# Starting the MLP weight loads and the last residual store across the attention-to-MLP boundary, with shared SBUF buffers

A Trainium2 kernel in raw Bass, reviewed for correctness before it was run.

## The reference

~~~python
import numpy as np
import jax
import jax.numpy as jnp
def _softmax(x, axis=-1):
    return jax.nn.softmax(x, axis=axis)
def _gelu(x):
    return jax.nn.gelu(x, approximate=True)
def _silu(x):
    return jax.nn.silu(x)
def _sigmoid(x):
    return jax.nn.sigmoid(x)
def _layernorm(x, axis=-1, eps=1e-05):
    m = jnp.mean(x, axis=axis, keepdims=True)
    v = jnp.var(x, axis=axis, keepdims=True)
    return (x - m) / jnp.sqrt(v + eps)
def _scatter_add(tgt, idx, src, axis=0):
    return tgt.at[idx].add(src)
def _segment_sum(src, seg, n):
    return jax.ops.segment_sum(src, seg, n)
kernel_name = 'mk_cond_seq_d1_seqx_r2_43efc5'
def setup_inputs(seed: int=0):
    np.random.seed(seed)
    _w = jnp.asarray
    def _rec_inputs():
        import jax
        import jax.numpy as jnp
        _rk = jax.random.key(seed)
        x = 7.22e-05 + 1 * jax.random.normal(jax.random.fold_in(_rk, 1), (8, 512, 512), jnp.float32)
        _lenS = 512 - jax.random.randint(jax.random.fold_in(_rk, 7), (8,), 0, max(1, 512 // 4) + 1, jnp.int32)
        _lenS2 = 512 - jax.random.randint(jax.random.fold_in(_rk, 8), (8,), 0, max(1, 512 // 4) + 1, jnp.int32)
        cond_1024 = 0.0061147 + 1.02565 * jax.random.normal(jax.random.fold_in(_rk, 11), (8, 512), jnp.float32)
        return (x, cond_1024)
    x, cond_1024 = _rec_inputs()
    def _L0_cond_setup():
        import jax, jax.numpy as jnp
        import numpy as np
        D = 512
        H = 16
        HKV = 4
        HD = D // H
        REP = H // HKV
        DFF = 2048
        B, N = (4, 1024)
        EPS = 1e-05
        WSCALE = 0.02
        def _ln(x):
            m = jnp.mean(x, axis=-1, keepdims=True)
            v = jnp.mean(jnp.square(x - m), axis=-1, keepdims=True)
            return (x - m) * jax.lax.rsqrt(v + EPS)
        def _gqa_attn(h, wq, wk, wv, wo):
            b, n, d = h.shape
            q = (h @ wq.T).reshape(b, n, HKV, REP, HD)
            k = (h @ wk.T).reshape(b, n, HKV, HD)
            v = (h @ wv.T).reshape(b, n, HKV, HD)
            scores = jnp.einsum('bqgrh,bkgh->bgrqk', q, k) * (1.0 / np.sqrt(HD))
            a = jax.nn.softmax(scores, axis=-1)
            out = jnp.einsum('bgrqk,bkgh->bqgrh', a, v).reshape(b, n, d)
            return out @ wo.T
        def _mlp(h, w1, b1, w2, b2):
            h = jax.nn.gelu(h @ w1.T + b1, approximate=False)
            return h @ w2.T + b2
        key = jax.random.key(seed)
        ks = jax.random.split(key, 10)
        return {'x': jax.random.normal(ks[0], (B, N, D), jnp.float32), 'c': jax.random.normal(ks[1], (B, D), jnp.float32), 'wq': jax.random.normal(ks[2], (D, D), jnp.float32) * WSCALE, 'wk': jax.random.normal(ks[3], (HKV * HD, D), jnp.float32) * WSCALE, 'wv': jax.random.normal(ks[4], (HKV * HD, D), jnp.float32) * WSCALE, 'wo': jax.random.normal(ks[5], (D, D), jnp.float32) * WSCALE, 'w1': jax.random.normal(ks[6], (DFF, D), jnp.float32) * WSCALE, 'b1': jnp.zeros((DFF,), jnp.float32), 'w2': jax.random.normal(ks[7], (D, DFF), jnp.float32) * WSCALE, 'b2': jnp.zeros((D,), jnp.float32), 'wc': jax.random.normal(ks[8], (6 * D, D), jnp.float32) * WSCALE, 'bc': jnp.zeros((6 * D,), jnp.float32)}
    _L0_cond_all = _L0_cond_setup()
    _L0_cond_in = {k: v for k, v in _L0_cond_all.items() if k in ('wq', 'wk', 'wv', 'wo', 'w1', 'b1', 'w2', 'b2', 'wc', 'bc')}
    del _L0_cond_all
    return {'x': x, 'cond_1024': cond_1024, 'L0_cond_wq': _L0_cond_in['wq'], 'L0_cond_wk': _L0_cond_in['wk'], 'L0_cond_wv': _L0_cond_in['wv'], 'L0_cond_wo': _L0_cond_in['wo'], 'L0_cond_w1': _L0_cond_in['w1'], 'L0_cond_b1': _L0_cond_in['b1'], 'L0_cond_w2': _L0_cond_in['w2'], 'L0_cond_b2': _L0_cond_in['b2'], 'L0_cond_wc': _L0_cond_in['wc'], 'L0_cond_bc': _L0_cond_in['bc']}
def reference(x, cond_1024, L0_cond_wq, L0_cond_wk, L0_cond_wv, L0_cond_wo, L0_cond_w1, L0_cond_b1, L0_cond_w2, L0_cond_b2, L0_cond_wc, L0_cond_bc):
    import jax
    import jax.numpy as jnp
    def _L0_cond_ref(x, c, wq, wk, wv, wo, w1, b1, w2, b2, wc, bc):
        import jax, jax.numpy as jnp
        import numpy as np
        D = 512
        H = 16
        HKV = 4
        HD = D // H
        REP = H // HKV
        DFF = 2048
        B, N = (4, 1024)
        EPS = 1e-05
        WSCALE = 0.02
        def _ln(x):
            m = jnp.mean(x, axis=-1, keepdims=True)
            v = jnp.mean(jnp.square(x - m), axis=-1, keepdims=True)
            return (x - m) * jax.lax.rsqrt(v + EPS)
        def _gqa_attn(h, wq, wk, wv, wo):
            b, n, d = h.shape
            q = (h @ wq.T).reshape(b, n, HKV, REP, HD)
            k = (h @ wk.T).reshape(b, n, HKV, HD)
            v = (h @ wv.T).reshape(b, n, HKV, HD)
            scores = jnp.einsum('bqgrh,bkgh->bgrqk', q, k) * (1.0 / np.sqrt(HD))
            a = jax.nn.softmax(scores, axis=-1)
            out = jnp.einsum('bgrqk,bkgh->bqgrh', a, v).reshape(b, n, d)
            return out @ wo.T
        def _mlp(h, w1, b1, w2, b2):
            h = jax.nn.gelu(h @ w1.T + b1, approximate=False)
            return h @ w2.T + b2
        cond = jax.nn.silu(c) @ wc.T + bc
        sh1, sc1, g1, sh2, sc2, g2 = jnp.split(cond, 6, axis=-1)
        sh1, sc1, g1 = (sh1[:, None], sc1[:, None], g1[:, None])
        sh2, sc2, g2 = (sh2[:, None], sc2[:, None], g2[:, None])
        h = _ln(x) * (1.0 + sc1) + sh1
        x = x + g1 * _gqa_attn(h, wq, wk, wv, wo)
        h = _ln(x) * (1.0 + sc2) + sh2
        x = x + g2 * _mlp(h, w1, b1, w2, b2)
        return x
    x = _L0_cond_ref(x, cond_1024, L0_cond_wq, L0_cond_wk, L0_cond_wv, L0_cond_wo, L0_cond_w1, L0_cond_b1, L0_cond_w2, L0_cond_b2, L0_cond_wc, L0_cond_bc)
    return x
_drawn_inputs = setup_inputs
def setup_inputs(seed=0):
    import zlib
    import numpy as np
    out = dict(_drawn_inputs(seed))
    spreads = {'L0_cond_b1': (0.0, 0.542), 'L0_cond_b2': (0.0, 0.31), 'L0_cond_bc': (0.0, 0.1)}
    factors = {'L0_cond_wq': 8.0, 'L0_cond_wk': 8.0, 'L0_cond_wv': 2.97, 'L0_cond_wo': 3.152}
    for name, (base, spread) in spreads.items():
        noise = np.random.default_rng([zlib.crc32(name.encode()), seed]).standard_normal(out[name].shape)
        drawn = base * np.exp(spread * noise) if base else spread * noise
        out[name] = jnp.asarray(drawn.astype(out[name].dtype))
    for name, factor in factors.items():
        out[name] = (out[name] * factor).astype(out[name].dtype)
    return out
~~~

## The kernel before

This version passed the check below.

Parts that the change does not touch are left out, as marked.

~~~python
import concourse.bass as bass
from concourse import mybir
from contextlib import ExitStack
P = 128
B, N, D = 8, 512, 512
HKV, R, HD = 4, 4, 32
DFF = 2048
TT = N // P
KD = D // P
NJ = DFF // P
NC = 6 * KD
SH1, SC1, G1, SH2, SC2, G2 = (i * KD for i in range(6))
EPS = 1e-5
SCORE_SCALE = 1.0 / float(HD) ** 0.5
STACK = 3 * HD
SHIFT = STACK + 2
FILL = {(0, 0): ["VT", "Q2"], (0, 3): ["Q3"], (1, 0): ["O0"], (1, 1): ["O1"], (1, 2): ["O2"], (1, 3): ["T0", "T1", "O3"],
        (2, 0): ["T2", "T3"], (2, 1): ["K"], (2, 2): ["Q0"], (2, 3): ["Q1"], (3, 3): ["V"]}
ROWS_IN_SLOT = [6, 6, 4, 0]
FIRST_ROW = [sum(ROWS_IN_SLOT[:i]) for i in range(TT)]
TAKER = {"T": "act", "V": "act", "K": "dve", "Q": "dve", "O": "dve"}
def fill(g, kt, has_last, has_next):
    return [n for n in FILL.get((g, kt), [])
            if (has_last or n[0] != "O") and (has_next or n not in ("K", "Q0", "Q1", "V"))]
class Units:
# ... lines 26 to 32 left out
    def taken(self, name):
        who = TAKER[name[0]]
        mine = [n for n in self.order if TAKER[n[0]] == who]
        return self.base[who] + (mine.index(name) + 1)
    def after(self):
        return {k: self.base[k] + n for k, n in sizes(self.order).items()}
def sizes(order):
# ... lines 40 to 54 left out
ROWS = R * TT
def row_no(b, g, i):
    return b * (HKV * (ROWS + 1)) + (g * (ROWS + 1) + i)
def layer_kernel(nc, x, cond, wq, wk, wv, wo, w1, b1, w2, b2, wc, bc, out):
    f32, f32r = mybir.dt.float32, mybir.dt.float32r
    ALU, ACT, AX = mybir.AluOpType, mybir.ActivationFunctionType, mybir.AxisListType
    x1_dram = nc.dram_tensor("x1_scratch", (B, N, D), f32, kind="Internal").ap()
    gate_dram = nc.dram_tensor("gate_scratch", (B, 2, D), f32, kind="Internal").ap()
    def seq_dram(t, b):
        return t[bass.ds(b, 1), :, :].rearrange("a (t p) d -> p (a t) d", p=P)
    def as_f32(ap):
        return ap.bitcast(f32)
    with ExitStack() as ctx:
        def sb(stack, name, shape, dt=f32):
            return stack.enter_context(nc.sbuf_tensor(name, shape, dt))
        def ps(stack, name, shape, dt=f32):
            return stack.enter_context(nc.psum_tensor(name, shape, dt))
        def sem(name):
            return ctx.enter_context(nc.semaphore(name))
        ident = sb(ctx, "ident", [P, P])
        cond_cols = sb(ctx, "cond_cols", [P, B, NC])
        bias_cols = sb(ctx, "bias_cols", [P, NC + NJ])
        neg_half = sb(ctx, "neg_half", [P, TT])
        xa = sb(ctx, "xa", [P, TT, D])
        stats = sb(ctx, "stats", [P, TT, 6])
        mean_var = sb(ctx, "mean_var", [P, TT, 2])
        var_eps = sb(ctx, "var_eps", [P, TT])
        rstd = sb(ctx, "rstd", [P, TT])
        shift_col = sb(ctx, "shift_col", [P, TT])
        cond_now = sb(ctx, "cond_now", [P, NC])
        h_full = [sb(ctx, f"h_full{i}", [P, N]) for i in range(2)]
        h = [sb(ctx, f"h{i}", [P, KD, N], f32r) for i in range(2)]
        norm_bufs = (xa, stats, mean_var, var_eps, rstd, shift_col, cond_now, h_full, h)
        attn_ctx = ExitStack()
        with attn_ctx:
            wq_t = [sb(attn_ctx, f"wq_t{i}", [P, KD, D], f32r) for i in range(2)]
            wk_t = [sb(attn_ctx, f"wk_t{i}", [P, KD, P], f32r) for i in range(2)]
            wv_t = [sb(attn_ctx, f"wv_t{i}", [P, KD, P], f32r) for i in range(2)]
            wo_t = [sb(attn_ctx, f"wo_t{i}", [P, KD, D], f32r) for i in range(2)]
            prologue(nc, f32, f32r, ALU, ACT, sb, ps, sem, ident, cond_cols, bias_cols, neg_half,
                     wq_t, wk_t, wv_t, wo_t, cond, wq, wk, wv, wo, b1, wc, bc, gate_dram)
            attention(nc, f32, f32r, ALU, ACT, AX, sb, ps, sem, as_f32, seq_dram, ident, cond_cols, neg_half, norm_bufs,
                      wq_t, wk_t, wv_t, wo_t, x, x1_dram, gate_dram)
        mlp(nc, f32, f32r, ALU, ACT, sb, ps, sem, as_f32, seq_dram, ident, cond_cols, bias_cols, neg_half, norm_bufs,
            w1, w2, b2, x1_dram, gate_dram, out)
def prologue(nc, f32, f32r, ALU, ACT, sb, ps, sem, ident, cond_cols, bias_cols, neg_half,
             wq_t, wk_t, wv_t, wo_t, cond, wq, wk, wv, wo, b1, wc, bc, gate_dram):
    with ExitStack() as st:
        c_row = sb(st, "c_row", [B, D])
        silu_row = sb(st, "silu_row", [B, D])
        silu_t = sb(st, "silu_t", [P, KD, B])
        bias_rows = sb(st, "bias_rows", [NC + NJ, P])
        wc_in = sb(st, "wc_in", [P, NC, D])
        wc_turned = [sb(st, f"wc_turned{i}", [P, KD, P]) for i in range(4)]
        gate_rows = sb(st, "gate_rows", [B, 2, D])
        attn_in = {"q": sb(st, "wq_in", [P, KD, D]), "k": sb(st, "wk_in", [P, 1, D]),
                   "v": sb(st, "wv_in", [P, 1, D]), "o": sb(st, "wo_in", [P, KD, D])}
# ... lines 112 to 131 left out
        with nc.Block() as block:
            @block.sync
            def _(sp):
# ... lines 135 to 137 left out
                for n, w in (("q", wq), ("k", wk), ("v", wv), ("o", wo)):
                    sp.dma_start(attn_in[n][:, :, :], w.rearrange("(o p) i -> p o i", p=P)).then_inc(w_loaded[n], 16)
                for i in range(6):
                    sp.dma_start(wc_in[:, KD * i:KD * i + KD, :],
                                 wc[D * i:D * i + D, :].rearrange("(o p) i -> p o i", p=P)).then_inc(wc_loaded[i], 16)
                sp.wait_ge(gates_taken, 2)
                sp.dma_start(gate_dram, gate_rows[:, :, :]).then_inc(gates_stored, 16)
                sp.wait_ge(gates_stored, 16)
            @block.gpsimd
            def _(pool):
                nc.gpsimd.memset(ident[:, :], 0.0).then_inc(ident_zero, 1)
                pool.wait_ge(ident_zero, 1)
                nc.gpsimd.affine_select(out=ident[:, :], in_=ident[:, :], compare_op=ALU.not_equal, fill=1.0,
                                        base=0, pattern=[[-1, P]], channel_multiplier=1).then_inc(ident_ready, 1)
                nc.gpsimd.memset(neg_half[:, :], -0.5).then_inc(ident_zero, 1)
            @block.scalar
            def _(act):
                act.wait_ge(c_loaded, 16)
                nc.scalar.activation(silu_row[:, :], c_row[:, :], ACT.Silu).then_inc(silu_done, 1)
                for u in range(len(w_units)):
                    act.wait_ge(w_turned, u + 1)
                    nc.scalar.activation(unit_dst(u, 0), w_bank[u % 2][:, :], ACT.Copy).then_inc(w_hi, 1)
                for j in range(0, NC, 2):
# ... lines 161 to 192 left out
            def _(pe):
# ... lines 194 to 201 left out
                nc.tensor.transpose(small_bank[:, 0:NC + NJ], bias_rows[:, :],
                                    ident[0:NC + NJ, 0:NC + NJ]).then_inc(bias_turned, 1)
                for u, (which, kt) in enumerate(w_units):
                    pe.wait_ge(w_loaded[which], 16)
                    if u >= 2:
                        pe.wait_ge(w_split, u - 1)
                    for i in range(KD):
                        src = (attn_in[which][:, i, kt * P:kt * P + P] if which in "qo"
                               else attn_in[which][:, 0, i * P:i * P + P])
                        last = nc.tensor.transpose(w_bank[u % 2][:, i * P:i * P + P], src, ident[:, :])
                    last.then_inc(w_turned, 1)
                for j in range(NC + 1):
                    if j < NC:
# ... lines 215 to 223 left out
                        pe.wait_ge(wc_taken[i % 2], i // 2 + 1)
                        for kt in range(KD):
                            last = nc.tensor.matmul(cond_bank[:, i, :], wc_turned[i % 4][:, kt, :], silu_t[:, kt, :],
                                                    start=(kt == 0), stop=(kt == KD - 1))
                        last.then_inc(cond_done, 1)
                pe.wait_ge(cond_ready, NC)
                pe.wait_ge(w_split, len(w_units))
                for i, j0 in enumerate((G1, G2)):
                    for kt in range(KD):
                        last = nc.tensor.transpose(w_bank[i][0:B, kt * P:kt * P + P], cond_cols[:, :, j0 + kt],
                                                   ident[:, :])
                    last.then_inc(gates_turned, 1)
def attention(nc, f32, f32r, ALU, ACT, AX, sb, ps, sem, as_f32, seq_dram, ident, cond_cols, neg_half, norm_bufs,
              wq_t, wk_t, wv_t, wo_t, x, x1_dram, gate_dram):
    xa, stats, mean_var, var_eps, rstd, shift_col, cond_now, h_full, h = norm_bufs
    with ExitStack() as st:
        k_part = [sb(st, f"k_part{i}", [P, N], f32r) for i in range(2)]
        q_part = [[sb(st, f"q_part{s}{i}", [P, N], f32r) for i in range(2)] for s in range(2)]
        v_full = sb(st, "v_full", [P, N])
        v = sb(st, "v", [P, TT, P])
        k_stack = sb(st, "k_stack", [P, HKV, N], f32r)
        q_stack = sb(st, "q_stack", [P, HKV, R, N], f32r)
        neg_max = sb(st, "neg_max", [P, 2, ROWS])
        max_row = [sb(st, f"max_row{i}", [ROWS, P], f32r) for i in range(2)]
        probs = [sb(st, f"probs{i}", [P, R, N]) for i in range(TT)]
        probs_sum = sb(st, "probs_sum", [P, R, N])
        ones = sb(st, "ones", [P, HD])
        inverse = sb(st, "inverse", [P, N])
        refined = sb(st, "refined", [P, N])
        attn_raw = sb(st, "attn_raw", [P, N])
        attn_full = sb(st, "attn_full", [P, N])
        attn = [sb(st, f"attn{i}", [P, HKV, N], f32r) for i in range(2)]
        gated = [sb(st, f"gated{i}", [P, D]) for i in range(2)]
        resid = sb(st, "resid", [P, TT, D])
        gate_now = sb(st, "gate_now", [P, D])
        key_bank = [ps(st, f"key_bank{i}", [P, N]) for i in range(2)]
        row_bank = [ps(st, f"row_bank{i}", [P, N]) for i in range(2)]
        proj_bank = [ps(st, f"proj_bank{i}", [P, N]) for i in range(2)]
        pv_bank = ps(st, "pv_bank", [P, N])
        sum_bank = ps(st, "sum_bank", [P, N])
        proj_ready = sem("proj_ready")
        proj_taken = {"act": sem("proj_taken_act"), "dve": sem("proj_taken_dve")}
        row_ready, row_taken = sem("row_ready"), sem("row_taken")
        consts_ready = sem("consts_ready")
        x_loaded, stats_done, moments_done, eps_added = sem("x_loaded"), sem("stats_done"), sem("moments_done"), sem("eps_added")
        rstd_ready, shift_ready, normed, cond_copied = sem("rstd_ready"), sem("shift_ready"), sem("normed"), sem("cond_copied")
        h_hi, h_split, k_hi, q_hi = sem("h_hi"), sem("h_split"), sem("k_hi"), sem("q_hi")
        k_stacked = [sem(f"k_stacked{g}") for g in range(HKV)]
        q_stacked = [[sem(f"q_stacked{i}{r}") for r in range(R)] for i in range(2)]
        max_hi, max_stacked = sem("max_hi"), sem("max_stacked")
        keys_scored, exp_done, pv_done, pv_copied = sem("keys_scored"), sem("exp_done"), sem("pv_done"), sem("pv_copied")
        added, sums_ready, log_done, inverse_ready = sem("added"), sem("sums_ready"), sem("log_done"), sem("inverse_ready")
        sums_taken, refined_done, attn_scaled = sem("sums_taken"), sem("refined_done"), sem("attn_scaled")
        attn_hi, attn_split = sem("attn_hi"), sem("attn_split")
        gate_loaded, resid_loaded, x1_added, x1_stored = sem("gate_loaded"), sem("resid_loaded"), sem("x1_added"), sem("x1_stored")
        STACKED = 3 * 16
        def group_no(b, g):
            return b * HKV + g
        def tile_no(b, g, kt):
            return b * (HKV * TT) + (g * TT + kt)
        def exps_no(b, g, kt):
            return b * (HKV * TT * R) + (g * TT + kt) * R
        def queries_stacked(b, g):
            return b * (HKV // 2 * STACKED) + (g // 2 + 1) * STACKED
        def rowed(b, g, has_next):
            if g + 1 < HKV:
                return b, g + 1
            return (b + 1, 0) if has_next else None
        def sequences(eng, before, sequence, after):
            before()
            sequence(0, False, True)
# ... lines 295 to 298 left out
        with nc.Block() as block:
            @block.sync
            def _(sp):
                def load_x(src, b):
                    sp.dma_start(xa[:, :, :], seq_dram(src, b)).then_inc(x_loaded, 16)
                def load_resid(b):
                    sp.dma_start(gate_now[:, :], gate_dram[bass.ds(b, 1), 0, :].partition_broadcast(P)
                                 .rearrange("p a d -> p (a d)")).then_inc(gate_loaded, 16)
                    sp.dma_start(resid[:, :, :], seq_dram(x, b)).then_inc(resid_loaded, 16)
                def store_x1(b):
                    sp.wait_ge(x1_added, b * TT + TT)
                    sp.dma_start(seq_dram(x1_dram, b), resid[:, :, :]).then_inc(x1_stored, 16)
                    sp.wait_ge(x1_stored, b * 16 + 16)
                def stack_k(g):
                    for row, part in ((0, 0), (1, 0), (2, 1)):
                        sp.dma_start(as_f32(k_stack[HD * row:HD * row + HD, g, :]),
                                     as_f32(k_part[part][HD * g:HD * g + HD, :])).then_inc(k_stacked[g], 16)
                def stack_q(u, g, heads=range(R)):
                    if 0 in heads:
                        sp.wait_ge(proj_taken["dve"], u.taken(f"Q{g}"))
                    for r in heads:
                        for row, part in ((0, 0), (1, 1), (2, 0)):
                            sp.dma_start(as_f32(q_stack[HD * row:HD * row + HD, g, r, :]),
                                         as_f32(q_part[g % 2][part][HD * r:HD * r + HD, :])).then_inc(q_stacked[g % 2][r], 16)
                def stack_max(b, g):
                    sp.wait_ge(row_taken, row_no(b, g, ROWS) + 1)
                    for part in range(2):
                        row = as_f32(q_stack[STACK + part:STACK + part + 1, g, :, :])
                        sp.dma_start(row.rearrange("o r n -> o (r n)"), as_f32(max_row[part][:, :])).then_inc(max_stacked, 16)
                def before():
                    u = before_units()
                    load_x(x, 0)
# ... lines 331 to 336 left out
                def sequence(b, has_last, has_next):
                    u = seq_units(b, has_last, has_next)
                    if has_last:
                        sp.wait_ge(keys_scored, exps_no(b, 0, 0))
                        stack_k(HKV - 1)
                    if has_next:
                        load_x(x, b + 1)
                    else:
                        load_x(x1_dram, 0)
                    stack_q(u, 2)
                    stack_max(b, 1)
                    stack_q(u, 3)
                    stack_max(b, 2)
                    if has_last:
                        store_x1(b - 1)
                    load_resid(b)
                    if has_next:
                        sp.wait_ge(proj_taken["dve"], u.taken("K"))
                        stack_k(0)
                        stack_k(1)
                    stack_max(b, 3)
                    if has_next:
                        stack_q(u, 0)
                        stack_q(u, 1)
                        stack_k(2)
                        stack_max(b + 1, 0)
                sequences(sp, before, sequence, store_x1)
            @block.gpsimd
            def _(pool):
                def rstd_of(b):
                    pool.wait_ge(eps_added, b + 1)
                    nc.gpsimd.tensor_tensor(rstd[:, :], var_eps[:, :], neg_half[:, :], ALU.pow).then_inc(rstd_ready, 1)
                def add_probs(b, g, kt):
                    pool.wait_ge(exp_done, exps_no(b, g, kt) + R)
                    if kt > 1:
                        pool.wait_ge(added, group_no(b, g) * (TT - 1) + (kt - 1))
                    first_in = probs[0] if kt == 1 else probs_sum
                    nc.gpsimd.tensor_tensor(probs_sum[:, :, :], first_in[:, :, :], probs[kt][:, :, :],
                                            ALU.add).then_inc(added, 1)
                def add_resid(b, tt, u):
                    if tt == 0:
                        pool.wait_ge(resid_loaded, b * 16 + 16)
                    pool.wait_ge(proj_taken["dve"], u.taken(f"O{tt}"))
                    nc.gpsimd.tensor_tensor(resid[:, tt, :], resid[:, tt, :], gated[tt % 2][:, :],
                                            ALU.add).then_inc(x1_added, 1)
                def before():
                    nc.gpsimd.memset(as_f32(k_stack[STACK:SHIFT, :, :]), 1.0).then_inc(consts_ready, 1)
                    pool.wait_ge(consts_ready, 1)
                    nc.gpsimd.memset(ones[:, :], 1.0).then_inc(consts_ready, 1)
                    rstd_of(0)
                def sequence(b, has_last, has_next):
                    u = seq_units(b, has_last, has_next)
                    for g in range(HKV):
# ... lines 390 to 397 left out
                        if g == 0:
                            rstd_of(b + 1)
                def after(b):
                    for tt in range(TT):
                        add_resid(b, tt, after_units())
                sequences(pool, before, sequence, after)
            @block.scalar
            def _(act):
# ... lines 406 to 423 left out
                def k_high(b, u, is_first=False):
                    act.wait_ge(proj_ready, u.ready("K"))
                    if not is_first:
                        act.wait_ge(k_stacked[HKV - 1], b * STACKED)
                    nc.scalar.activation(k_part[0][:, :], proj_bank[u.bank("K")][:, :], ACT.Copy).then_inc(k_hi, 1)
                def q_high(b, g, u, is_first=False):
                    act.wait_ge(proj_ready, u.ready(f"Q{g}"))
                    if not (is_first and g < 2):
                        for r in range(R):
                            act.wait_ge(q_stacked[g % 2][r], queries_stacked(b, g) - STACKED)
                    nc.scalar.activation(q_part[g % 2][0][:, :], proj_bank[u.bank(f"Q{g}")][:, :], ACT.Copy,
                                         scale=SCORE_SCALE).then_inc(q_hi, 1)
# ... lines 436 to 469 left out
                def attn_high(b, g):
                    act.wait_ge(attn_scaled, group_no(b, g) + 1)
                    nc.scalar.activation(attn[0][:, g, :], attn_full[:, :], ACT.Copy).then_inc(attn_hi, 1)
                def before():
                    u = before_units()
                    nc.scalar.preload_act_table_set("natural_log_exp_and_others")
# ... lines 476 to 481 left out
                    max_high(0, 0, is_first=True)
                def slot(b, g, kt, u, has_last, has_next):
                    prev = (b, g - 1) if g > 0 else (b - 1, HKV - 1) if has_last else None
                    first_group = (g == 1 and not has_last)
# ... lines 486 to 503 left out
                    for name in fill(g, kt, has_last, has_next):
# ... lines 505 to 515 left out
                        elif name[0] == "Q":
                            q_high(b if name in ("Q2", "Q3") else b + 1, int(name[1]), u)
                def sequence(b, has_last, has_next):
                    u = seq_units(b, has_last, has_next)
                    for g in range(HKV):
                        for kt in range(TT):
                            slot(b, g, kt, u, has_last, has_next)
                def after(b):
                    copy_pv(b, HKV - 1)
                    invert(b, HKV - 1)
# ... lines 526 to 528 left out
            def _(dve):
# ... lines 530 to 560 left out
                def row_max(b, g, i):
                    dve.wait_ge(row_ready, row_no(b, g, i) + 1)
                    nc.vector.tensor_reduce(out=neg_max[:, g % 2, i:i + 1], in_=row_bank[(g + i) % 2][:, :], op=ALU.max,
                                            axis=AX.X, negate=True).then_inc(row_taken, 1)
                def max_low(b, g):
                    dve.wait_ge(max_hi, group_no(b, g) + 1)
                    nc.vector.tensor_tensor(max_row[1][:, :], row_bank[g % 2][0:ROWS, 0:P],
                                            as_f32(max_row[0][:, :]), ALU.subtract).then_inc(row_taken, 1)
                def refine(b, g):
                    n = group_no(b, g) + 1
# ... lines 571 to 627 left out
                def norm_ahead(b, g, kt):
# ... lines 629 to 636 left out
                    if (g, kt) == (1, 1):
                        shift_of(b + 1)
                def slot(b, g, kt, u, has_last, has_next):
                    prev = (b, g - 1) if g > 0 else (b - 1, HKV - 1) if has_last else None
                    to_row = [(*rowed(b, g, has_next), i) for i in range(FIRST_ROW[kt], FIRST_ROW[kt] + ROWS_IN_SLOT[kt])
# ... lines 642 to 663 left out
                    if g == HKV - 1 and not has_next and kt > 0:
                        add_probs(b, g, kt)
                def sequence(b, has_last, has_next):
                    u = seq_units(b, has_last, has_next)
                    for g in range(HKV):
                        for kt in range(TT):
                            slot(b, g, kt, u, has_last, has_next)
                def after(b):
                    refine(b, HKV - 1)
                    divide(b, HKV - 1)
# ... lines 674 to 678 left out
            def _(pe):
# ... lines 680 to 733 left out
                def rows(b, g, i):
                    if i == 0:
                        pe.wait_ge(k_stacked[g], b * STACKED + STACKED)
                    if i % TT == 0:
                        pe.wait_ge(q_stacked[g % 2][i // TT], queries_stacked(b, g))
                    if not (isinstance(b, int) and b == 0 and g == 0 and i < 2):
                        pe.wait_ge(row_taken, row_no(b, g, i) - 1)
# ... lines 741 to 743 left out
                def turn_max(b, g):
                    pe.wait_ge(row_taken, row_no(b, g, ROWS))
                    nc.tensor.transpose(row_bank[g % 2][0:ROWS, 0:P], neg_max[:, g % 2, :], ident[:, :]).then_inc(row_ready, 1)
                def scores(b, g, kt, r, has_last):
                    if kt == 0 and r == 0:
# ... lines 749 to 761 left out
                def sums(b, g, is_first=False):
# ... lines 763 to 768 left out
                    last.then_inc(sums_ready, 1)
                def before():
                    u = before_units()
                    for kt in range(KD):
# ... lines 773 to 784 left out
                def do(name, half, b, u):
# ... lines 786 to 795 left out
                    else:
                        project_out(b - 1, int(name[1]), u, half)
                def slot(b, g, kt, u, has_last, has_next):
                    prev = (b, g - 1) if g > 0 else (b - 1, HKV - 1) if has_last else None
                    parts = [(name, half) for name in fill(g, kt, has_last, has_next)
# ... lines 801 to 829 left out
                    some_rows(len(to_row))
                def sequence(b, has_last, has_next):
                    u = seq_units(b, has_last, has_next)
                    for g in range(HKV):
                        for kt in range(TT):
                            slot(b, g, kt, u, has_last, has_next)
                def after(b):
                    u = after_units()
                    values(b, HKV - 1, TT - 1)
                    for tt in range(2):
                        out_part(b, tt, u, range(HKV - 1))
                    sums(b, HKV - 1)
                    for tt in range(2):
                        out_part(b, tt, u, range(HKV - 1, HKV))
                    for tt in range(2, TT):
                        out_part(b, tt, u, range(HKV))
                sequences(pe, before, sequence, after)
def mlp(nc, f32, f32r, ALU, ACT, sb, ps, sem, as_f32, seq_dram, ident, cond_cols, bias_cols, neg_half, norm_bufs,
        w1, w2, b2, x1_dram, gate_dram, out):
    xb, stats, mean_var, var_eps, rstd, shift_col, cond_now, h_full, h = norm_bufs
    RING = 3
    with ExitStack() as st:
        w1_t = [sb(st, f"w1_t{i}", [P, KD, DFF], f32r) for i in range(2)]
        w2_t = [sb(st, f"w2_t{i}", [P, NJ, D], f32r) for i in range(2)]
        w1_in = [sb(st, f"w1_in{i}", [P, D]) for i in range(RING)]
        w2_in = [sb(st, f"w2_in{i}", [P, KD, P]) for i in range(RING)]
        gelu_full = [sb(st, f"gelu_full{i}", [P, N]) for i in range(2)]
        hidden = [[sb(st, f"hidden{s}{i}", [P, N], f32r) for i in range(2)] for s in range(2)]
        resid = sb(st, "resid2", [P, TT, D])
        y = sb(st, "y", [P, TT, D])
        gate_now = sb(st, "gate_now2", [P, D])
        b2_rows = sb(st, "b2_rows", [P, D])
        acc = [ps(st, f"acc{i}", [P, D]) for i in range(TT)]
        up = [ps(st, f"up{i}", [P, N]) for i in range(2)]
        turn = [ps(st, f"turn{i}", [P, N]) for i in range(2)]
        w_loaded = [sem(f"w_ring{i}") for i in range(RING)]
        x_loaded, stats_done, moments_done, eps_added = sem("x_loaded2"), sem("stats_done2"), sem("moments_done2"), sem("eps_added2")
        rstd_ready, shift_ready, normed, cond_copied = sem("rstd_ready2"), sem("shift_ready2"), sem("normed2"), sem("cond_copied2")
        turned, turn_free, h_ready, h_hi, h_split = sem("turned"), sem("turn_free"), sem("h_ready2"), sem("h_hi2"), sem("h_split2")
        w_turned, w_hi, w_split = sem("w_turned2"), sem("w_hi2"), sem("w_split2")
        up_ready, gelu_done, hid_hi, hid_split, down_done = sem("up_ready"), sem("gelu_done"), sem("hid_hi"), sem("hid_split"), sem("down_done")
        acc_ready, acc_taken, y_gated, y_added = sem("acc_ready"), sem("acc_taken"), sem("y_gated"), sem("y_added")
        b2_loaded, gate_loaded, resid_loaded, out_stored = sem("b2_loaded"), sem("gate_loaded2"), sem("resid_loaded2"), sem("out_stored")
        def sequences(eng, body):
            body(0, True, True)
            with eng.Fori(1, B - 1) as b:
                body(b, False, True)
            body(B - 1, False, False)
        with nc.Block() as block:
            @block.sync
            def _(sp):
                def body(b, is_first, has_next):
                    if is_first:
                        sp.dma_start(b2_rows[:, :], b2.rearrange("(a d) -> a d", a=1).partition_broadcast(P).rearrange("p a d -> p (a d)")).then_inc(b2_loaded, 16)
                        for j in range(NJ):
                            if j == RING:
                                load_next(b, is_first)
                            if j >= RING:
                                sp.wait_ge(w_turned, 2 * (j - RING) + 2)
                            sp.dma_start(w1_in[j % RING][:, :], w1[j * P:j * P + P, :]).then_inc(w_loaded[j % RING], 16)
                            sp.dma_start(w2_in[j % RING][:, :, :],
                                         w2[:, j * P:j * P + P].rearrange("(o p) i -> p o i", p=P)).then_inc(w_loaded[j % RING], 16)
                    elif has_next:
                        load_next(b, is_first)
                    if not is_first:
                        store(b - 1)
                    sp.dma_start(gate_now[:, :], gate_dram[bass.ds(b, 1), 1, :].partition_broadcast(P).rearrange("p a d -> p (a d)")).then_inc(gate_loaded, 16)
                    sp.dma_start(resid[:, :, :], seq_dram(x1_dram, b)).then_inc(resid_loaded, 16)
                    if not has_next:
                        store(b)
                def load_next(b, is_first):
                    if not is_first:
                        sp.wait_ge(turned, b * KD)
                    sp.dma_start(xb[:, :, :], seq_dram(x1_dram, b + 1)).then_inc(x_loaded, 16)
                def store(b):
                    sp.wait_ge(y_added, b * TT + TT)
                    sp.dma_start(seq_dram(out, b), y[:, :, :]).then_inc(out_stored, 16)
                    sp.wait_ge(out_stored, b * 16 + 16)
                sequences(sp, body)
            @block.gpsimd
            def _(pool):
                def next_rstd(b):
                    pool.wait_ge(eps_added, b + 1)
                    nc.gpsimd.tensor_tensor(rstd[:, :], var_eps[:, :], neg_half[:, :], ALU.pow).then_inc(rstd_ready, 1)
                def body(b, is_first, has_next):
                    if has_next:
                        next_rstd(b)
                    pool.wait_ge(gate_loaded, b * 16 + 16)
                    pool.wait_ge(resid_loaded, b * 16 + 16)
                    for tt in range(TT):
                        n = b * TT + (tt + 1)
                        pool.wait_ge(acc_taken, n)
                        nc.gpsimd.tensor_tensor(y[:, tt, :], y[:, tt, :], gate_now[:, :], ALU.mult).then_inc(y_gated, 1)
                        pool.wait_ge(y_gated, n)
                        nc.gpsimd.tensor_tensor(y[:, tt, :], y[:, tt, :], resid[:, tt, :], ALU.add).then_inc(y_added, 1)
                sequences(pool, body)
            @block.scalar
            def _(act):
# ... lines 928 to 941 left out
                def weights_high(j):
                    act.wait_ge(w_turned, 2 * j + 1)
                    nc.scalar.activation(w1_t[0][:, :, j * P:j * P + P], turn[0][:, :].rearrange("p (k n) -> p k n", k=KD),
                                         ACT.Copy).then_inc(w_hi, 1)
                    act.wait_ge(w_turned, 2 * j + 2)
                    nc.scalar.activation(w2_t[0][:, j, :], turn[1][:, :], ACT.Copy).then_inc(w_hi, 1)
                def body(b, is_first, has_next):
                    if is_first:
# ... lines 950 to 966 left out
            def _(dve):
                def next_tile_stats(b):
                    nc.vector.tensor_copy(cond_now[:, :], cond_cols[:, bass.ds(b + 1, 1), :].rearrange("p a j -> p (a j)")).then_inc(cond_copied, 1)
                    dve.wait_ge(x_loaded, b * 16 + 16)
                    for tt in range(TT):
# ... lines 972 to 988 left out
                def weights_low(j):
                    dve.wait_ge(w_hi, 2 * j + 1)
                    nc.vector.tensor_tensor(w1_t[1][:, :, j * P:j * P + P], turn[0][:, :].rearrange("p (k n) -> p k n", k=KD),
                                            as_f32(w1_t[0][:, :, j * P:j * P + P]), ALU.subtract).then_inc(w_split, 1)
                    dve.wait_ge(w_hi, 2 * j + 2)
                    nc.vector.tensor_tensor(w2_t[1][:, j, :], turn[1][:, :], as_f32(w2_t[0][:, j, :]),
# ... lines 995 to 1035 left out
            def _(pe):
                PASSES = ((0, 0), (0, 1), (1, 0))
# ... lines 1038 to 1047 left out
                        last = nc.tensor.transpose(turn[kt % 2][:, tt * P:tt * P + P], xb[:, tt, kt * P:kt * P + P], ident[:, :])
                    last.then_inc(turned, 1)
                def turn_weights(j):
                    pe.wait_ge(w_loaded[j % RING], 32 * (j // RING) + 32)
                    if j > 0:
                        pe.wait_ge(w_split, 2 * j - 1)
                    for kt in range(KD):
                        last = nc.tensor.transpose(turn[0][:, kt * P:kt * P + P], w1_in[j % RING][:, kt * P:kt * P + P], ident[:, :])
                    last.then_inc(w_turned, 1)
                    if j > 0:
                        pe.wait_ge(w_split, 2 * j)
                    for o in range(KD):
                        last = nc.tensor.transpose(turn[1][:, o * P:o * P + P], w2_in[j % RING][:, o, :], ident[:, :])
                    last.then_inc(w_turned, 1)
                def up_product(b, j, is_first):
                    if is_first:
                        pe.wait_ge(w_split, 2 * j + 2)
                    if not (is_first and j < 2):
                        pe.wait_ge(gelu_done, b * NJ + (j - 1))
                    for kt in range(KD):
                        if j == 0 and not is_first:
                            pe.wait_ge(h_split, b * KD - KD + (kt + 1))
                        for n, (i, k) in enumerate(PASSES):
                            last = nc.tensor.matmul(up[j % 2][:, :], w1_t[i][:, kt, j * P:j * P + P], h[k][:, kt, :],
                                                    start=(kt == 0 and n == 0), stop=(kt == KD - 1 and n == 2))
# ... lines 1073 to 1099 left out
_INS = ["x", "cond_1024", "L0_cond_wq", "L0_cond_wk", "L0_cond_wv", "L0_cond_wo", "L0_cond_w1", "L0_cond_b1",
        "L0_cond_w2", "L0_cond_b2", "L0_cond_wc", "L0_cond_bc"]
def kernel(**inputs):
# ... lines 1103 to 1108 left out
    for name in _INS:
        a = _np.ascontiguousarray(inputs[name])
        arrays[f"in_{name}_dram"] = a
        args.append(nc.dram_tensor(f"in_{name}_dram", a.shape, _mybir.dt.from_np(a.dtype), kind="ExternalInput").ap())
    out = nc.dram_tensor("out_0_dram", (B, N, D), _mybir.dt.float32, kind="ExternalOutput").ap()
# ... lines 1114 to 1117 left out
~~~

## The change

The change overlaps the tail of the attention phase with the start of the MLP phase. The K and Q split buffers become a shared `spare` ring that outlives attention, and the first three blocks of `w1` and `w2` are loaded into it once the last stacking DMAs have read it. `resid`, `gate_now`, `x1_stored` and the ring semaphores move to the outer scope. The last `x1` store can then stay in flight past the block's end, and the MLP waits for it only before it reloads `resid`.

~~~diff
--- before.py
+++ after.py
@@ -7,8 +7,9 @@
 DFF = 2048
 TT = N // P
 KD = D // P
 NJ = DFF // P
+RING = 3
 NC = 6 * KD
 SH1, SC1, G1, SH2, SC2, G2 = (i * KD for i in range(6))
 EPS = 1e-5
 SCORE_SCALE = 1.0 / float(HD) ** 0.5
@@ -83,8 +84,17 @@
         shift_col = sb(ctx, "shift_col", [P, TT])
         cond_now = sb(ctx, "cond_now", [P, NC])
         h_full = [sb(ctx, f"h_full{i}", [P, N]) for i in range(2)]
         h = [sb(ctx, f"h{i}", [P, KD, N], f32r) for i in range(2)]
+        spare = [[sb(ctx, f"spare{i}{j}", [P, N], f32r) for j in range(2)] for i in range(RING)]
+        resid = sb(ctx, "resid", [P, TT, D])
+        gate_now = sb(ctx, "gate_now", [P, D])
+        x1_stored = sem("x1_stored")
+        w_loaded = [sem(f"w_ring{i}") for i in range(RING)]
+        def load_weights(sp, j):
+            sp.dma_start(as_f32(spare[j % RING][0][:, :]), w1[j * P:j * P + P, :]).then_inc(w_loaded[j % RING], 16)
+            sp.dma_start(as_f32(spare[j % RING][1][:, :]).rearrange("p (o i) -> p o i", o=KD),
+                         w2[:, j * P:j * P + P].rearrange("(o p) i -> p o i", p=P)).then_inc(w_loaded[j % RING], 16)
         norm_bufs = (xa, stats, mean_var, var_eps, rstd, shift_col, cond_now, h_full, h)
         attn_ctx = ExitStack()
         with attn_ctx:
             wq_t = [sb(attn_ctx, f"wq_t{i}", [P, KD, D], f32r) for i in range(2)]
@@ -92,12 +102,12 @@
             wv_t = [sb(attn_ctx, f"wv_t{i}", [P, KD, P], f32r) for i in range(2)]
             wo_t = [sb(attn_ctx, f"wo_t{i}", [P, KD, D], f32r) for i in range(2)]
             prologue(nc, f32, f32r, ALU, ACT, sb, ps, sem, ident, cond_cols, bias_cols, neg_half,
                      wq_t, wk_t, wv_t, wo_t, cond, wq, wk, wv, wo, b1, wc, bc, gate_dram)
-            attention(nc, f32, f32r, ALU, ACT, AX, sb, ps, sem, as_f32, seq_dram, ident, cond_cols, neg_half, norm_bufs,
-                      wq_t, wk_t, wv_t, wo_t, x, x1_dram, gate_dram)
+            attention(nc, f32, f32r, ALU, ACT, AX, sb, ps, sem, as_f32, seq_dram, ident, cond_cols, neg_half, norm_bufs, spare, resid,
+                      gate_now, x1_stored, load_weights, wq_t, wk_t, wv_t, wo_t, x, x1_dram, gate_dram)
         mlp(nc, f32, f32r, ALU, ACT, sb, ps, sem, as_f32, seq_dram, ident, cond_cols, bias_cols, neg_half, norm_bufs,
-            w1, w2, b2, x1_dram, gate_dram, out)
+            spare, resid, gate_now, x1_stored, w_loaded, load_weights, b2, x1_dram, gate_dram, out)
 def prologue(nc, f32, f32r, ALU, ACT, sb, ps, sem, ident, cond_cols, bias_cols, neg_half,
              wq_t, wk_t, wv_t, wo_t, cond, wq, wk, wv, wo, b1, wc, bc, gate_dram):
     with ExitStack() as st:
         c_row = sb(st, "c_row", [B, D])
@@ -232,14 +242,13 @@
                     for kt in range(KD):
                         last = nc.tensor.transpose(w_bank[i][0:B, kt * P:kt * P + P], cond_cols[:, :, j0 + kt],
                                                    ident[:, :])
                     last.then_inc(gates_turned, 1)
-def attention(nc, f32, f32r, ALU, ACT, AX, sb, ps, sem, as_f32, seq_dram, ident, cond_cols, neg_half, norm_bufs,
-              wq_t, wk_t, wv_t, wo_t, x, x1_dram, gate_dram):
+def attention(nc, f32, f32r, ALU, ACT, AX, sb, ps, sem, as_f32, seq_dram, ident, cond_cols, neg_half, norm_bufs, spare, resid,
+              gate_now, x1_stored, load_weights, wq_t, wk_t, wv_t, wo_t, x, x1_dram, gate_dram):
     xa, stats, mean_var, var_eps, rstd, shift_col, cond_now, h_full, h = norm_bufs
     with ExitStack() as st:
-        k_part = [sb(st, f"k_part{i}", [P, N], f32r) for i in range(2)]
-        q_part = [[sb(st, f"q_part{s}{i}", [P, N], f32r) for i in range(2)] for s in range(2)]
+        k_part, q_part = spare[0], spare[1:]
         v_full = sb(st, "v_full", [P, N])
         v = sb(st, "v", [P, TT, P])
         k_stack = sb(st, "k_stack", [P, HKV, N], f32r)
         q_stack = sb(st, "q_stack", [P, HKV, R, N], f32r)
@@ -253,10 +262,8 @@
         attn_raw = sb(st, "attn_raw", [P, N])
         attn_full = sb(st, "attn_full", [P, N])
         attn = [sb(st, f"attn{i}", [P, HKV, N], f32r) for i in range(2)]
         gated = [sb(st, f"gated{i}", [P, D]) for i in range(2)]
-        resid = sb(st, "resid", [P, TT, D])
-        gate_now = sb(st, "gate_now", [P, D])
         key_bank = [ps(st, f"key_bank{i}", [P, N]) for i in range(2)]
         row_bank = [ps(st, f"row_bank{i}", [P, N]) for i in range(2)]
         proj_bank = [ps(st, f"proj_bank{i}", [P, N]) for i in range(2)]
         pv_bank = ps(st, "pv_bank", [P, N])
@@ -274,9 +281,9 @@
         keys_scored, exp_done, pv_done, pv_copied = sem("keys_scored"), sem("exp_done"), sem("pv_done"), sem("pv_copied")
         added, sums_ready, log_done, inverse_ready = sem("added"), sem("sums_ready"), sem("log_done"), sem("inverse_ready")
         sums_taken, refined_done, attn_scaled = sem("sums_taken"), sem("refined_done"), sem("attn_scaled")
         attn_hi, attn_split = sem("attn_hi"), sem("attn_split")
-        gate_loaded, resid_loaded, x1_added, x1_stored = sem("gate_loaded"), sem("resid_loaded"), sem("x1_added"), sem("x1_stored")
+        gate_loaded, resid_loaded, x1_added = sem("gate_loaded"), sem("resid_loaded"), sem("x1_added")
         STACKED = 3 * 16
         def group_no(b, g):
             return b * HKV + g
         def tile_no(b, g, kt):
@@ -307,9 +314,8 @@
                     sp.dma_start(resid[:, :, :], seq_dram(x, b)).then_inc(resid_loaded, 16)
                 def store_x1(b):
                     sp.wait_ge(x1_added, b * TT + TT)
                     sp.dma_start(seq_dram(x1_dram, b), resid[:, :, :]).then_inc(x1_stored, 16)
-                    sp.wait_ge(x1_stored, b * 16 + 16)
                 def stack_k(g):
                     for row, part in ((0, 0), (1, 0), (2, 1)):
                         sp.dma_start(as_f32(k_stack[HD * row:HD * row + HD, g, :]),
                                      as_f32(k_part[part][HD * g:HD * g + HD, :])).then_inc(k_stacked[g], 16)
@@ -348,8 +354,9 @@
                     stack_q(u, 3)
                     stack_max(b, 2)
                     if has_last:
                         store_x1(b - 1)
+                        sp.wait_ge(x1_stored, b * 16)
                     load_resid(b)
                     if has_next:
                         sp.wait_ge(proj_taken["dve"], u.taken("K"))
                         stack_k(0)
@@ -359,9 +366,17 @@
                         stack_q(u, 0)
                         stack_q(u, 1)
                         stack_k(2)
                         stack_max(b + 1, 0)
-                sequences(sp, before, sequence, store_x1)
+                def after(b):
+                    for g in range(HKV):
+                        sp.wait_ge(k_stacked[g], b * STACKED + STACKED)
+                        for i in range(2):
+                            sp.wait_ge(q_stacked[i][g], queries_stacked(b, 2))
+                    for j in range(RING):
+                        load_weights(sp, j)
+                    store_x1(b)
+                sequences(sp, before, sequence, after)
             @block.gpsimd
             def _(pool):
                 def rstd_of(b):
                     pool.wait_ge(eps_added, b + 1)
@@ -844,26 +859,21 @@
                     for tt in range(2, TT):
                         out_part(b, tt, u, range(HKV))
                 sequences(pe, before, sequence, after)
 def mlp(nc, f32, f32r, ALU, ACT, sb, ps, sem, as_f32, seq_dram, ident, cond_cols, bias_cols, neg_half, norm_bufs,
-        w1, w2, b2, x1_dram, gate_dram, out):
+        spare, resid, gate_now, x1_stored, w_loaded, load_weights, b2, x1_dram, gate_dram, out):
     xb, stats, mean_var, var_eps, rstd, shift_col, cond_now, h_full, h = norm_bufs
-    RING = 3
     with ExitStack() as st:
         w1_t = [sb(st, f"w1_t{i}", [P, KD, DFF], f32r) for i in range(2)]
         w2_t = [sb(st, f"w2_t{i}", [P, NJ, D], f32r) for i in range(2)]
-        w1_in = [sb(st, f"w1_in{i}", [P, D]) for i in range(RING)]
-        w2_in = [sb(st, f"w2_in{i}", [P, KD, P]) for i in range(RING)]
         gelu_full = [sb(st, f"gelu_full{i}", [P, N]) for i in range(2)]
         hidden = [[sb(st, f"hidden{s}{i}", [P, N], f32r) for i in range(2)] for s in range(2)]
-        resid = sb(st, "resid2", [P, TT, D])
         y = sb(st, "y", [P, TT, D])
-        gate_now = sb(st, "gate_now2", [P, D])
         b2_rows = sb(st, "b2_rows", [P, D])
         acc = [ps(st, f"acc{i}", [P, D]) for i in range(TT)]
         up = [ps(st, f"up{i}", [P, N]) for i in range(2)]
         turn = [ps(st, f"turn{i}", [P, N]) for i in range(2)]
-        w_loaded = [sem(f"w_ring{i}") for i in range(RING)]
+        w1_in, w2_in = [as_f32(slot[0][:, :]) for slot in spare], [as_f32(slot[1][:, :]) for slot in spare]
         x_loaded, stats_done, moments_done, eps_added = sem("x_loaded2"), sem("stats_done2"), sem("moments_done2"), sem("eps_added2")
         rstd_ready, shift_ready, normed, cond_copied = sem("rstd_ready2"), sem("shift_ready2"), sem("normed2"), sem("cond_copied2")
         turned, turn_free, h_ready, h_hi, h_split = sem("turned"), sem("turn_free"), sem("h_ready2"), sem("h_hi2"), sem("h_split2")
         w_turned, w_hi, w_split = sem("w_turned2"), sem("w_hi2"), sem("w_split2")
@@ -880,16 +890,13 @@
             def _(sp):
                 def body(b, is_first, has_next):
                     if is_first:
                         sp.dma_start(b2_rows[:, :], b2.rearrange("(a d) -> a d", a=1).partition_broadcast(P).rearrange("p a d -> p (a d)")).then_inc(b2_loaded, 16)
-                        for j in range(NJ):
-                            if j == RING:
-                                load_next(b, is_first)
-                            if j >= RING:
-                                sp.wait_ge(w_turned, 2 * (j - RING) + 2)
-                            sp.dma_start(w1_in[j % RING][:, :], w1[j * P:j * P + P, :]).then_inc(w_loaded[j % RING], 16)
-                            sp.dma_start(w2_in[j % RING][:, :, :],
-                                         w2[:, j * P:j * P + P].rearrange("(o p) i -> p o i", p=P)).then_inc(w_loaded[j % RING], 16)
+                        load_next(b, is_first)
+                        for j in range(RING, NJ):
+                            sp.wait_ge(w_turned, 2 * (j - RING) + 2)
+                            load_weights(sp, j)
+                        sp.wait_ge(x1_stored, B * 16)
                     elif has_next:
                         load_next(b, is_first)
                     if not is_first:
                         store(b - 1)
@@ -1056,9 +1063,9 @@
                     last.then_inc(w_turned, 1)
                     if j > 0:
                         pe.wait_ge(w_split, 2 * j)
                     for o in range(KD):
-                        last = nc.tensor.transpose(turn[1][:, o * P:o * P + P], w2_in[j % RING][:, o, :], ident[:, :])
+                        last = nc.tensor.transpose(turn[1][:, o * P:o * P + P], w2_in[j % RING][:, o * P:o * P + P], ident[:, :])
                     last.then_inc(w_turned, 1)
                 def up_product(b, j, is_first):
                     if is_first:
                         pe.wait_ge(w_split, 2 * j + 2)
~~~

## The check

The check is the build for the chip, then a run in the instruction-level simulator with its race detector on. The run must end, and the outputs must be finite and agree with the reference within bounds. The ways it can end:

A. it passes
B. a data race: two accesses to the same memory (SBUF, PSUM or DRAM) that nothing orders, a PSUM bank conflict among them
C. a semaphore race: a wait that different increments can meet, or an increment or clear that is not ordered with a wait and can change what the wait sees
D. deadlock or hang: instructions wait on each other for ever, whether the build finds the cycle, the simulator stops, or the run times out
E. NaN or inf turns up in an output or on the way
F. wrong values: finite, but they differ from the reference by more than the check allows
G. a read of memory that was never written or still holds another tile's data, or an access out of bounds
H. the build refuses the kernel: no space, an operand or instruction that the hardware rules do not allow, or a check of the builder such as low-precision accumulation
I. the chip stops the program with an error

## The review, before the run

**Reuse of `spare` (highest risk).** `k_part, q_part = spare[0], spare[1:]`, and `load_weights` overwrites all six tiles in SP's `after`.
- The last readers are the stacking DMAs.
- `k_stacked[g]` receives three increments of 16 per sequence, over eight sequences: 384. The wait is `b * STACKED + STACKED` with b = 7, also 384.
- `q_stacked[i][r]` receives 48 for each of two groups per sequence: 8 × 96 = 768. `queries_stacked(7, 2)` = 7 × 96 + 96 = 768. The index `g` stands in for the head, and HKV = R = 4, so all eight semaphores are covered.
- Both waits equal the full total, so no partial set of completions can meet them.

ACT writes part 0. DVE then forms part 1 and increments `proj_taken["dve"]`. SP waited for that count before it issued the stacking DMAs (`u.taken(f"Q{g}")`, `u.taken("K")`), so engine accesses are ordered too. In the last sequence `fill` drops K, Q0, Q1 and V, so no later K or Q projection writes these tiles.

**Weight ring.** `after` issues j = 0..2, one slot and one semaphore each, with two increments of 16. PE waits for `32 * (j // RING) + 32`. The MLP continues at j = 3 after `w_turned >= 2 * (j - RING) + 2`, which means both transposes of the slot's previous tenant are done. No block is loaded twice or skipped.

**Last `x1` store.** Inside the loop the wait is now `x1_stored >= b * 16` after `store_x1(b - 1)`, the same number as before. Only sequence 7 crosses the boundary.
- Its source `resid` now lives in `ctx`, so MLP allocations cannot land on it.
- The MLP waits for `x1_stored >= B * 16` = 128 before the DMA that overwrites `resid`.
- `load_next(0)` runs before that wait. It reads `x1_dram[1]`, whose store was waited for in sequence 2 and which is disjoint from sequence 7.
- Sequence 7 is read much later, after the wait.

**`gate_now`.** The last DVE reads feed `proj_taken`, then Pool's `x1_added`, which SP awaits in `store_x1`. The MLP reload is therefore ordered even without the block barrier.

**`xa`.** `load_next` for the first sequence now stands ahead of the weight loads left in the MLP. The old order had no engine wait before it either (`j < RING`). The same boundary between blocks as before orders it.

**Deadlock.** SP's new waits in `after` are on DMAs it has already issued. The MLP's `x1_stored` wait follows a store already issued. Neither depends on later SP work.

**SBUF space.** 22 KiB per partition moves outward (12 + 8 + 2). Attention and MLP keep their totals, near 205 and 202 KiB. The prologue grows from about 154 to about 176 KiB: 52 outer, 40 attention weights, 85 of its own. The Trainium skill's SBUF page gives roughly 208 KiB usable.

**Shapes and dtypes.** N = D = 512, so `[P, N]` holds a `w1` block. The `(o i)` view with o = 4 holds a `w2` block, and PE reads `o * P:o * P + P` to match. DMA destinations and transpose inputs are both `as_f32`, so there is no cast, and the transpose dtypes agree with `turn` and `ident`. No raw weights are read as f32r.

**Scope.** `RING` is now global. `w1` and `w2` are captured by `load_weights`, and the shown MLP code no longer uses them directly.

**Least trusted place.** The DMAs in flight across the end of the attention block deserve the least trust. Their buffers and semaphores live in `ctx`, and every consumer has an explicit wait. What remains is a builder or detector rule at block ends that the listing does not show.

Numerics are unchanged.

A 88%, B 4%, C 2%, D 1%, E 1%, F 1%, G 1%, H 2%, I 0%.

Forecast: A

## The result

The version passed the check.

## Which parts matter

Each of these was run through the same check:

- the change without its part at lines 96 to 241 (from `attention(nc, f32, f32r, ALU, ACT, AX, sb, ps, sem, as_f32, seq_dram, `) of the kernel before: was refused by the build ("AssertionError: ran out of SBUF while allocating tensor attn1 (dt.float32r[128, 4, 512]); need 8192B, have 2912B (base=226432, top=229344) /   line 1122, in kernel: layer_kernel(nc, *args, out) /   line 106, in layer_kernel: attention(nc, f32, f32r, ALU, ACT, AX, sb, ps, sem, as_f32, seq_dram, ident, cond_cols, neg_half, norm_bufs,")
- the change without its part at lines 257 to 311 (from `resid = sb(st, "resid", [P, TT, D])`) of the kernel before: was refused by the build ("ValueError: Tensor name 'resid' already used (TensorDebugInfo(tensor_name='resid', format='NHC', shape=VecI64([128, 4, 512]))) /   line 1124, in kernel: layer_kernel(nc, *args, out) /   line 106, in layer_kernel: attention(nc, f32, f32r, ALU, ACT, AX, sb, ps, sem, as_f32, seq_dram, ident, cond_cols, neg_half, norm_bufs, spare, resid,")

## Why

The two runs with a part left out decide the allocation side. The synchronisation below is argued from code; no run isolates it.

**SBUF space.** `k_part, q_part = spare[0], spare[1:]` gives attention no storage of its own for the six split tiles. Without the part that holds this line, the build stopped at `attn1`: "need 8192B, have 2912B (base=226432, top=229344)". Six `[P, N]` tiles of 2048 B each, 12288 B, were then held twice. Removing that copy and adding `attn1` (8192 B) and the two `gated` tiles (4096 B) ends at 226432 again. By that count, about 2.9 KB stays free in attention. Sharing the tiles is therefore a condition for the kernel to build.

**Names.** `resid` and `gate_now` now live in `ctx`. Without the part that removes their inner allocations, the build refused with "Tensor name 'resid' already used". That part also drops the inner `x1_stored` and the old wait in `store_x1`, so the run says nothing about those two alone.

**Overwriting the split tiles.** `load_weights` writes tiles that the stacking DMAs read. The Trainium skill's page "DMA: Bandwidth & Descriptors" says that two DMAs on one queue are not ordered and that the completion semaphore is what orders them. SP's `after` waits for `b * STACKED + STACKED`, which is 7 × 48 + 48 = 384, on each `k_stacked`. It waits for `queries_stacked(b, 2)`, which is 7 × 96 + 96 = 768, on all eight `q_stacked`. Both are the full totals over eight sequences, so no smaller set of completions can meet them. Using `queries_stacked(b, 0)` would ask for 720 only; the last head copies of groups 2 and 3 would then rest on SP's earlier wait in `stack_max(b, 3)`, whose `row_taken` count comes after PE's own `q_stacked` waits in `rows` (not run). Engine writes to the tiles come earlier, because the stacking DMAs were issued after `proj_taken` waits such as `u.taken(f"Q{g}")`.

**The ring.** Each block adds 2 × 16 to its own slot's semaphore. PE waits for `32 * (j // RING) + 32`: 32 for blocks 0 to 2, 64 for block 3. Block 3 is issued only after `w_turned` reaches 2, when both transposes of block 0 have completed. The MLP loop starts at `RING` because `after` has already issued the loads of the first blocks; these counts allow for one load of each block.

**The last store.** In the loop, `sp.wait_ge(x1_stored, b * 16)` asks for the number that the old wait inside `store_x1(b - 1)` asked for. Only sequence 7's store crosses into the MLP. Its source `resid` is in `ctx`, so no MLP tensor takes its bytes. `sp.wait_ge(x1_stored, B * 16)`, that is 128, stands before SP reloads `resid` and before any later read of `x1_dram` for sequence 7. The earlier `load_next` reads sequence 1, whose store was waited for in sequence 2. With the 128 wait, the store has completed before the reload overwrites its source.

**Layout.** The destination view `"p (o i) -> p o i"` and PE's slice `o * P:o * P + P` address the same columns. Both sides go through `as_f32`, so no cast arises.

**Not settled.** What the end of a block itself orders is not in the code shown. No speed figure is given, so whether the overlap saves time is open.

## On a chip

The pass gives no measure of time, so whether the early weight loads shorten a run on the chip is open; nothing shown answers it. The DMA order should carry over, since the waits ask for full increments and the Trainium skill's page "DMA: Bandwidth & Descriptors" says that data has landed once those arrive, but the hand-over between blocks rests on code that is not shown.

## The review in hindsight

The forecast was right. Its central step was comparing each new wait with its semaphore's final total: "Both waits equal the full total, so no partial set of completions can meet them." With that closed, it followed the one store that crosses the boundary to the wait for 128.

The space count also held. It put attention near 205 KiB against roughly 208 KiB, about 3 KiB to spare. The refused build allows the same conclusion: counting back from its message leaves 2912 B.

It did not say that this fit depends on the split tiles being shared. It wrote "Attention and MLP keep their totals" without noting that a second copy of 12 KiB would exceed the limit, which the first run with a part left out shows. This is an omission of emphasis and did not affect the forecast.

## What to carry to other kernels

When a buffer moves to an outer scope, remove its inner allocation in the same change and recount the fullest phase: one copy of the split tiles left behind ran out of SBUF here, and one leftover tensor name was refused. When new DMAs write into a buffer that earlier DMAs read, check that the writer first waits on something that cannot be met until every one of those reads has completed, such as the full count issued so far on each completion semaphore, because issuing both from one queue does not always order them. For a store left in flight past a phase, find the wait that precedes the next write of its source and the next read of its destination.
